# Weight-load signalling between SP's per-expert DMAs and Pool's high/low weight split, in a raw-Bass AdaLN, attention and top-p MoE block

A Trainium2 kernel in raw Bass, reviewed for correctness before it was run.

## The reference

~~~python
import numpy as np
import jax
import jax.numpy as jnp
def _softmax(x, axis=-1):
    return jax.nn.softmax(x, axis=axis)
def _gelu(x):
    return jax.nn.gelu(x, approximate=True)
def _silu(x):
    return jax.nn.silu(x)
def _sigmoid(x):
    return jax.nn.sigmoid(x)
def _layernorm(x, axis=-1, eps=1e-05):
    m = jnp.mean(x, axis=axis, keepdims=True)
    v = jnp.var(x, axis=axis, keepdims=True)
    return (x - m) / jnp.sqrt(v + eps)
def _scatter_add(tgt, idx, src, axis=0):
    return tgt.at[idx].add(src)
def _segment_sum(src, seg, n):
    return jax.ops.segment_sum(src, seg, n)
kernel_name = 'mk_adaln_d1_jaxref_r8_98fe88'
def setup_inputs(seed: int=0):
    np.random.seed(seed)
    _w = jnp.asarray
    def _L0_attn_setup():
        import jax, jax.numpy as jnp
        import numpy as np
        EMBED_DIM = 256
        NUM_HEADS = 16
        NUM_KV_HEADS = 4
        HEAD_DIM = EMBED_DIM // NUM_HEADS
        KV_DIM = NUM_KV_HEADS * HEAD_DIM
        B, N = (2, 256)
        RMS_EPS = float(jnp.finfo(jnp.float32).eps)
        L2_EPS = 1e-12
        def _rms_norm(t):
            ms = jnp.mean(t * t, axis=-1, keepdims=True)
            return t * jax.lax.rsqrt(ms + RMS_EPS)
        key = jax.random.key(seed)
        ks = jax.random.split(key, 5)
        s = EMBED_DIM ** (-0.5)
        return {'x': jax.random.normal(ks[0], (B, N, EMBED_DIM), dtype=jnp.float32), 'Wq': jax.random.normal(ks[1], (EMBED_DIM, EMBED_DIM), dtype=jnp.float32) * s, 'Wk': jax.random.normal(ks[2], (KV_DIM, EMBED_DIM), dtype=jnp.float32) * s, 'Wv': jax.random.normal(ks[3], (KV_DIM, EMBED_DIM), dtype=jnp.float32) * s, 'Wo': jax.random.normal(ks[4], (EMBED_DIM, EMBED_DIM), dtype=jnp.float32) * s}
    _L0_attn_in = _L0_attn_setup()
    def _L0_ffn_setup():
        import jax, jax.numpy as jnp
        import numpy as np
        TOP_P = 0.9
        S, B, H, I, E = (256, 4, 256, 512, 8)
        def _top_p_weights(probs, top_p):
            order = jnp.argsort(-probs, axis=-1)
            sp = jnp.take_along_axis(probs, order, axis=-1)
            cum = jnp.cumsum(sp, axis=-1)
            exceed = cum > top_p
            first_idx = jnp.argmax(exceed, axis=-1)
            first = jnp.arange(probs.shape[-1])[None, :] == first_idx[:, None]
            keep = ~exceed | first
            kept = jnp.where(keep, sp, 0.0)
            t_idx = jnp.arange(probs.shape[0])[:, None]
            return jnp.zeros_like(probs).at[t_idx, order].set(kept)
        key = jax.random.key(seed)
        ks = jax.random.split(key, 5)
        scale = 0.02
        return {'hidden_states': jax.random.normal(ks[0], (S, B, H), dtype=jnp.float32), 'router_w': jax.random.normal(ks[1], (E, H), dtype=jnp.float32) * scale, 'gate_w': jax.random.normal(ks[2], (E, I, H), dtype=jnp.float32) * scale, 'up_w': jax.random.normal(ks[3], (E, I, H), dtype=jnp.float32) * scale, 'down_w': jax.random.normal(ks[4], (E, H, I), dtype=jnp.float32) * scale}
    _L0_ffn_in = _L0_ffn_setup()
    _L0_c = _w((lambda *s: np.random.randn(*s).astype(np.float32) * 0.05)(4, 256))
    _L0_wmod = _w((lambda *s: np.random.randn(*s).astype(np.float32) * 0.05)(256, 6 * 256) * 256 ** (-0.5))
    _d = {'L0_attn_x': _L0_attn_in['x'], 'L0_attn_Wq': _L0_attn_in['Wq'], 'L0_attn_Wk': _L0_attn_in['Wk'], 'L0_attn_Wv': _L0_attn_in['Wv'], 'L0_attn_Wo': _L0_attn_in['Wo'], 'L0_ffn_router_w': _L0_ffn_in['router_w'], 'L0_ffn_gate_w': _L0_ffn_in['gate_w'], 'L0_ffn_up_w': _L0_ffn_in['up_w'], 'L0_ffn_down_w': _L0_ffn_in['down_w'], 'L0_c': _L0_c, 'L0_wmod': _L0_wmod}
    _x0 = _d['L0_attn_x']
    _d['L0_attn_x'] = jax.random.normal(jax.random.fold_in(jax.random.key(seed), 1), (4, 512, 256), dtype=_x0.dtype)
    del _x0
    return _d
def reference(L0_attn_x, L0_attn_Wq, L0_attn_Wk, L0_attn_Wv, L0_attn_Wo, L0_ffn_router_w, L0_ffn_gate_w, L0_ffn_up_w, L0_ffn_down_w, L0_c, L0_wmod):
    def _L0_attn_ref(x, Wq, Wk, Wv, Wo):
        import jax, jax.numpy as jnp
        import numpy as np
        EMBED_DIM = 256
        NUM_HEADS = 16
        NUM_KV_HEADS = 4
        HEAD_DIM = EMBED_DIM // NUM_HEADS
        KV_DIM = NUM_KV_HEADS * HEAD_DIM
        B, N = (2, 256)
        RMS_EPS = float(jnp.finfo(jnp.float32).eps)
        L2_EPS = 1e-12
        def _rms_norm(t):
            ms = jnp.mean(t * t, axis=-1, keepdims=True)
            return t * jax.lax.rsqrt(ms + RMS_EPS)
        Bb, Nn, C = x.shape
        scale = HEAD_DIM ** (-0.5)
        rep = NUM_HEADS // NUM_KV_HEADS
        q = jnp.einsum('bnc,oc->bno', x, Wq).reshape(Bb, Nn, NUM_HEADS, HEAD_DIM).transpose(0, 2, 1, 3)
        k = jnp.einsum('bnc,oc->bno', x, Wk).reshape(Bb, Nn, NUM_KV_HEADS, HEAD_DIM).transpose(0, 2, 1, 3)
        v = jnp.einsum('bnc,oc->bno', x, Wv).reshape(Bb, Nn, NUM_KV_HEADS, HEAD_DIM).transpose(0, 2, 1, 3)
        q = _rms_norm(q)
        k = _rms_norm(k)
        k = jnp.repeat(k, rep, axis=1)
        v = jnp.repeat(v, rep, axis=1)
        attn = jnp.einsum('bhqd,bhkd->bhqk', q, k) * scale
        attn = jax.nn.softmax(attn, axis=-1)
        y = jnp.einsum('bhqk,bhkd->bhqd', attn, v)
        vn = v / jnp.maximum(jnp.linalg.norm(v, axis=-1, keepdims=True), L2_EPS)
        y = y - jnp.sum(y * vn, axis=-1, keepdims=True) * vn
        y = y.transpose(0, 2, 1, 3).reshape(Bb, Nn, C)
        return jnp.einsum('bnc,oc->bno', y, Wo)
    def _L0_ffn_ref(hidden_states, router_w, gate_w, up_w, down_w):
        import jax, jax.numpy as jnp
        import numpy as np
        TOP_P = 0.9
        S, B, H, I, E = (256, 4, 256, 512, 8)
        def _top_p_weights(probs, top_p):
            order = jnp.argsort(-probs, axis=-1)
            sp = jnp.take_along_axis(probs, order, axis=-1)
            cum = jnp.cumsum(sp, axis=-1)
            exceed = cum > top_p
            first_idx = jnp.argmax(exceed, axis=-1)
            first = jnp.arange(probs.shape[-1])[None, :] == first_idx[:, None]
            keep = ~exceed | first
            kept = jnp.where(keep, sp, 0.0)
            t_idx = jnp.arange(probs.shape[0])[:, None]
            return jnp.zeros_like(probs).at[t_idx, order].set(kept)
        s, b, h = hidden_states.shape
        x = hidden_states.reshape(-1, h)
        probs = jax.nn.softmax(x @ router_w.T, axis=-1)
        w = _top_p_weights(probs, TOP_P)
        out = jnp.zeros_like(x)
        n_exp = router_w.shape[0]
        for e in range(n_exp):
            g = jax.nn.silu(x @ gate_w[e].T)
            u = x @ up_w[e].T
            y = g * u @ down_w[e].T
            out = out + y * w[:, e:e + 1]
        return out.reshape(s, b, h)
    x = L0_attn_x
    mod = (_silu(L0_c) @ L0_wmod).reshape(L0_c.shape[0], 6, 1, -1)
    sa, ca, ga, sb, cb, gb = (mod[:, 0], mod[:, 1], mod[:, 2], mod[:, 3], mod[:, 4], mod[:, 5])
    ga = (2 * (ga >= 0) - 1) * jnp.maximum(jnp.abs(ga), 0.25)
    gb = (2 * (gb >= 0) - 1) * jnp.maximum(jnp.abs(gb), 0.25)
    h = _layernorm(x, axis=-1) * (1 + ca) + sa
    x = x + ga * _L0_attn_ref(h, L0_attn_Wq, L0_attn_Wk, L0_attn_Wv, L0_attn_Wo)
    h = _layernorm(x, axis=-1) * (1 + cb) + sb
    x = x + gb * _L0_ffn_ref(h, L0_ffn_router_w, L0_ffn_gate_w, L0_ffn_up_w, L0_ffn_down_w)
    return x
_drawn_inputs = setup_inputs
def setup_inputs(seed=0):
    import zlib
    import numpy as np
    out = dict(_drawn_inputs(seed))
    spreads = {}
    factors = {'L0_attn_Wq': 3.025,
     'L0_attn_Wk': 3.022,
     'L0_ffn_router_w': 8.0,
     'L0_ffn_gate_w': 8.0,
     'L0_ffn_up_w': 8.0,
     'L0_ffn_down_w': 8.0}
    for name, (base, spread) in spreads.items():
        noise = np.random.default_rng([zlib.crc32(name.encode()), seed]).standard_normal(out[name].shape)
        drawn = base * np.exp(spread * noise) if base else spread * noise
        out[name] = jnp.asarray(drawn.astype(out[name].dtype))
    for name, factor in factors.items():
        out[name] = (out[name] * factor).astype(out[name].dtype)
    return out
~~~

## The kernel before

This version failed with a semaphore race:

~~~text
SemaphoreRace: Pool (I-146) waits for semaphore $104 w_loaded >= 16, which can be met by SP (I-75) (incremented it to 16) and also by SP (I-77) (incremented it to 48): on hardware the wait may pass after either.
~~~

~~~python
from contextlib import ExitStack
import concourse.bass as bass
import concourse.mybir as mybir
F32 = mybir.dt.float32
F32R = mybir.dt.float32r
BF16 = mybir.dt.bfloat16
ALU = mybir.AluOpType
ACT = mybir.ActivationFunctionType
AX = mybir.AxisListType
P = 128
LN_EPS = 1e-5
RMS_EPS = 1.1920928955078125e-07
L2_EPS_SQUARED = 1e-24
TOP_P = 0.9
GATE_LEAST = 0.25
SHIFT_A, SCALE_A, GATE_A, SHIFT_B, SCALE_B, GATE_B = range(6)
def adaln_block(nc, x, wqT, wkT, wvT, woT, routerT, gateT, upT, downT, cT, wmod, out):
    B, N, C = x.shape
    KC = C // P
    TT = N // P
    NT = B * TT
    T = B * N
    KV = wkT.shape[1]
    QKV = C + 2 * KV
    D = 16
    H = C // D
    G = KV // D
    R = H // G
    HG = H + G
    ALLH = H + 2 * G
    E, _, I = gateT.shape
    KI = I // P
    TERMS = 6
    QW = TERMS * D
    ATT_SCALE = float(D) ** -0.5
    UNITS = G * TT * 2
    YROWS = 32
    CH = N
    NCH = T // CH
    TPC = CH // P
    ctx = ExitStack()
    with ctx:
        def sb(name, shape, dt=F32):
            return ctx.enter_context(nc.sbuf_tensor(name, shape, dt))
        def sem(name):
            return ctx.enter_context(nc.semaphore(name))
        x_all = sb("x_all", [P, NT, C])
        h2_hi = sb("h2_hi", [P, KC, T], F32R)
        h2_lo = sb("h2_lo", [P, KC, T], F32R)
        logits = sb("logits", [P, NT, E])
        moe_w = sb("moe_w", [P, NT, E])
        gate_rows = sb("gate_rows", [P, 2 * B, C])
        mod_cols = sb("mod_cols", [P, 4, KC, B])
        ident = sb("ident", [P, P])
        ident_b = sb("ident_b", [P, P], BF16)
        minus_half = sb("minus_half", [P, TT * ALLH])
        w_in = [sb(f"w_in{n}", [P, I * KC]) for n in range(3)]
        w_hi = [[sb(f"w_hi0_{n}", [P, I * KC], F32R) for n in range(3)]]
        w_lo = [[sb(f"w_lo0_{n}", [P, I * KC], F32R) for n in range(3)]]
        idle = sb("idle", [P, 1])
        tie = sb("tie", [P, E, E])
        attention_only = ctx.enter_context(ExitStack())
        keep = ctx
        def sb(name, shape, dt=F32):
            return attention_only.enter_context(nc.sbuf_tensor(name, shape, dt))
        w_qkv = sb("w_qkv", [P, KC, QKV])
        w_o = sb("w_o", [P, KC, C])
        w_r = sb("w_r", [P, KC, E])
        w_mod = sb("w_mod", [P, KC, 6 * C])
        silu_c = sb("silu_c", [P, KC, B])
        silu_t = sb("silu_t", [P, KC, B])
        silu_wide = sb("silu_wide", [P, KC, B, P])
        stats = sb("stats", [P, TT, 6])
        mean_var = sb("mean_var", [P, TT, 2])
        rstd = sb("rstd", [P, TT])
        var_eps = sb("var_eps", [P, TT])
        idle_v = sb("idle_v", [P, 1])
        xhat = sb("xhat", [P, TT, C])
        hT = sb("hT", [P, KC, N])
        mods = sb("mods", [P, 4, KC])
        qkv = sb("qkv", [P, TT, QKV])
        squares = sb("squares", [P, QKV])
        norms = sb("norms", [P, TT, ALLH])
        rnorm = sb("rnorm", [P, TT, ALLH])
        qkn = sb("qkn", [P, HG * D])
        rest = sb("rest", [P, HG * D])
        q6 = sb("q6", [P, H, TERMS, D], BF16)
        k6 = sb("k6", [P, G, TERMS, D], BF16)
        vn = sb("vn", [P, TT, G, D])
        v_aug = sb("v_aug", [P, TT, G, YROWS])
        qT = sb("qT", [QW, H, N], BF16)
        kT = sb("kT", [QW, G, N], BF16)
        probs = sb("probs", [P, 3, R, N])
        yT = sb("yT", [P, 2, N])
        rden = sb("rden", [P, TT, R])
        yn = sb("yn", [P, TT, R, D])
        prod = sb("prod", [P, TT, R, D])
        dots = sb("dots", [P, TT, R])
        y_nat = sb("y_nat", [P, TT, C])
        att = sb("att", [P, C])
        attention_only.close()
        def sb(name, shape, dt=F32):
            return ctx.enter_context(nc.sbuf_tensor(name, shape, dt))
        w_hi.append([sb(f"w_hi1_{n}", [P, I * KC], F32R) for n in range(3)])
        w_lo.append([sb(f"w_lo1_{n}", [P, I * KC], F32R) for n in range(3)])
        a_hi = sb("a_hi", [P, 2, KI, CH], F32R)
        a_lo = sb("a_lo", [P, 2, KI, CH], F32R)
        a_full = sb("a_full", [P, 2, CH])
        silu_g = sb("silu_g", [P, 2, CH])
        acc = sb("acc", [P, NT, C])
        rt_max = sb("rt_max", [P, NT])
        rt_sum = sb("rt_sum", [P, NT])
        rt_p = sb("rt_p", [P, NT, E])
        rt_gt = sb("rt_gt", [P, NT, E, E])
        rt_ge = sb("rt_ge", [P, NT, E, E])
        rt_before = sb("rt_before", [P, NT, E])
        psS = ctx.enter_context(nc.psum_tensor("psS", [P, 2, 2, 512], F32))
        psY = ctx.enter_context(nc.psum_tensor("psY", [P, 2, 512], F32))
        psM = ctx.enter_context(nc.psum_tensor("psM", [P, 2, 512], F32))
        psM_b = psM[:, :, :].bitcast(BF16)
        c_in, x_in, wmod_in, wattn_in, w_loaded, y_out = map(sem, "c_in x_in wmod_in wattn_in w_loaded y_out".split())
        zeroed, consts, silu_step, silu_done, modc_ps, modc_done, modr_ps, gate_copied, gate_step, modr_done = map(
            sem, "zeroed consts silu_step silu_done modc_ps modc_done modr_ps gate_copied gate_step modr_done".split())
        (mods_done, bn_done, ln_stats, ln_eps, ln_rstd, xhat_done, xT_ps, hT_done, qkv_ps, qkv_sb, squared, sq_sum, norm_eps,
         rnorm_done, qkn_done, v_done, q_hi, rest_done, q_mid, split_done, tr_ps, trq_done, trk_done, tr_done, scores,
         probs_done, pv_done, y_ps, y_sb, yback_ps, rden_done, yn_done, prod_done, dots_done, along_done, y_done, yT2_ps,
         yT2_done, o_ps, o_gated, x2_done, h2f_done, h2hi_done, h2_done, logit_ps, logit_done) = map(sem, (
            "mods_done bn_done ln_stats ln_eps ln_rstd xhat_done xT_ps hT_done qkv_ps qkv_sb squared sq_sum norm_eps "
            "rnorm_done qkn_done v_done q_hi rest_done q_mid split_done tr_ps trq_done trk_done tr_done scores "
            "probs_done pv_done y_ps y_sb yback_ps rden_done yn_done prod_done dots_done along_done y_done yT2_ps "
            "yT2_done o_ps o_gated x2_done h2f_done h2hi_done h2_done logit_ps logit_done").split())
        idle_done, idle_v_done = sem("idle_done"), sem("idle_v_done")
        (rt_step, rt_exp, rt_mask, w_rounded, w_ready, gate_ps, up_ps, silu_ready, a_ready, a_rounded, a_split, down_ps,
         acc_done, acc_zero, out_step, out_ready) = map(sem, (
            "rt_step rt_exp rt_mask w_rounded w_ready gate_ps up_ps silu_ready a_ready a_rounded a_split down_ps "
            "acc_done acc_zero out_step out_ready").split())
        block = ctx.enter_context(nc.Block())
        def settle(pool, before):
            pool.wait_ge(idle_done, before)
            pool.tensor_tensor(idle[:, :], minus_half[:, 0:1], minus_half[:, 0:1], ALU.mult).then_inc(idle_done, 1)
        def settle_v(dve, before):
            dve.wait_ge(idle_v_done, before)
            dve.memset(idle_v[:, :], 0.0).then_inc(idle_v_done, 1)
        w_src = [w.rearrange("e (k p) n -> e p k n", p=P) for w in (gateT, upT, downT)]
        def bank(tt):
            return psS[:, tt // 2, tt % 2, :]
        def down_bank(n, tp):
            return (psY, psM)[n % 2][:, tp // 2, (tp % 2) * C:(tp % 2 + 1) * C]
        @block.sync
        def _(sp):
            sp.dma_start(silu_c[:, :, :], cT.rearrange("(k p) b -> p k b", p=P)).then_inc(c_in, 16)
            sp.dma_start(x_all[:, 0:TT, :], x[0].rearrange("(t p) c -> p t c", p=P)).then_inc(x_in, 16)
            sp.dma_start(w_mod[:, :, :], wmod.rearrange("(k p) n -> p k n", p=P)).then_inc(wmod_in, 16)
            for w, (a, z) in ((wqT, (0, C)), (wkT, (C, C + KV)), (wvT, (C + KV, QKV))):
                sp.dma_start(w_qkv[:, :, a:z], w.rearrange("(k p) n -> p k n", p=P)).then_inc(wattn_in, 16)
            sp.dma_start(w_o[:, :, :], woT.rearrange("(k p) n -> p k n", p=P)).then_inc(wattn_in, 16)
            sp.dma_start(w_r[:, :, :], routerT.rearrange("(k p) n -> p k n", p=P)).then_inc(wattn_in, 16)
            for b in range(1, B):
                sp.dma_start(x_all[:, b * TT:(b + 1) * TT, :],
                             x[b].rearrange("(t p) c -> p t c", p=P)).then_inc(x_in, 16)
            with sp.Fori(0, E) as e:
                sp.wait_ge(w_ready, e * 3)
                for n in range(3):
                    sp.dma_start(w_in[n][:, :].rearrange("p (k n) -> p k n", k=w_src[n].shape[2]),
                                 w_src[n][e]).then_inc(w_loaded, 16)
            for b in range(B):
                sp.wait_ge(out_ready, (b + 1) * TT)
                sp.dma_start(out[b].rearrange("(t p) c -> p t c", p=P), acc[:, b * TT:(b + 1) * TT, :]).then_inc(y_out, 16)
            sp.wait_ge(y_out, 16 * B)
        @block.gpsimd
        def _(pool):
            pool.memset(ident[:, :], 0.0).then_inc(zeroed, 1)
            pool.memset(ident_b[:, :], 0.0).then_inc(zeroed, 1)
            pool.memset(v_aug[:, :, :, D:YROWS], 0.0).then_inc(zeroed, 1)
            pool.memset(tie[:, :, :], 1.0).then_inc(zeroed, 1)
            pool.wait_ge(zeroed, 4)
            for m in (ident, ident_b):
                pool.affine_select(out=m[:, :], in_=m[:, :], compare_op=ALU.not_equal, fill=1.0, base=0,
                                   pattern=[[-1, P]], channel_multiplier=1).then_inc(consts, 1)
            pool.affine_select(out=tie[:, :, :], in_=tie[:, :, :], compare_op=ALU.is_gt, fill=0.0, base=0,
                               pattern=[[1, E], [-1, E]], channel_multiplier=0).then_inc(consts, 1)
            pool.memset(minus_half[:, :], -0.5).then_inc(consts, 1)
            pool.memset(v_aug[:, :, :, D:D + 1], 1.0).then_inc(consts, 1)
            pool.wait_ge(consts, 5)
            def layer_rstd(b, n):
                pool.wait_ge(ln_eps, b * 2 + n + 1)
                pool.tensor_tensor(rstd[:, :], var_eps[:, :], minus_half[:, 0:TT], ALU.pow).then_inc(ln_rstd, 1)
            def split_weights(e, half):
                for n in range(3):
                    pool.wait_ge(w_loaded, e * 48 + 16 * (n + 1))
                    settle(pool, B * KC + e * 3 + n)
                    pool.tensor_copy(w_hi[half][n][:, :], w_in[n][:, :]).then_inc(w_rounded, 1)
                    pool.wait_ge(w_rounded, e * 3 + n + 1)
                    pool.tensor_tensor(w_lo[half][n][:, :], w_in[n][:, :], w_hi[half][n][:, :].bitcast(F32),
                                       ALU.subtract).then_inc(w_ready, 1)
            with pool.Fori(0, B) as b:
                layer_rstd(b, 0)
                pool.wait_ge(norm_eps, b * 2 + 2)
                pool.tensor_tensor(rnorm[:, :, :].rearrange("p t h -> p (t h)"),
                                   norms[:, :, :].rearrange("p t h -> p (t h)"),
                                   minus_half[:, :], ALU.pow).then_inc(rnorm_done, 1)
                layer_rstd(b, 1)
                for k in range(KC):
                    pool.wait_ge(h2f_done, b * KC + k + 1)
                    settle(pool, b * KC + k)
                    pool.tensor_copy(h2_hi[:, k, bass.ds(b * N, N)], hT[:, k, :]).then_inc(h2hi_done, 1)
            split_weights(0, 0)
            pool.wait_ge(logit_done, B)
            pool.memset(acc[:, :, :], 0.0).then_inc(acc_zero, 1)
            split_weights(1, 1)
            with pool.Fori(1, E // 2) as e2:
                for half in range(2):
                    pool.wait_ge(down_ps, (2 * e2 + half - 1) * NCH * 2)
                    split_weights(2 * e2 + half, half)
        @block.scalar
        def _(act):
            act.wait_ge(c_in, 16)
            act.activation(silu_t[:, :, :], silu_c[:, :, :], ACT.Exp, scale=-1.0).then_inc(silu_step, 1)
            def modulate(b, n):
                for k in range(KC):
                    act.wait_ge(xT_ps, (b * 2 + n) * KC + k + 1)
                    if k == 0 and n == 0:
                        act.wait_ge(mods_done, b + 1)
                        act.wait_ge(h2_done, b * KC)
                        act.wait_ge(logit_ps, b)
                    if k == 0 and n == 1:
                        act.wait_ge(qkv_ps, (b + 1) * TT)
                    act.activation(hT[:, k, :], psM[:, k, :], ACT.Identity, bias=mods[:, 2 * n, k:k + 1],
                                   scale=mods[:, 2 * n + 1, k:k + 1]).then_inc(h2f_done if n else hT_done, 1)
            with act.Fori(0, B) as b:
                modulate(b, 0)
                for tt in range(TT):
                    act.wait_ge(qkv_ps, b * TT + tt + 1)
                    if tt == 0:
                        act.wait_ge(v_done, b * TT * 2)
                    act.copy(qkv[:, tt, :], bank(tt)[:, 0:QKV]).then_inc(qkv_sb, 1)
                for tt in range(TT):
                    act.wait_ge(qkn_done, b * TT + tt + 1)
                    act.wait_ge(tr_ps, 3 * (b * TT + tt))
                    qn = qkn[:, 0:H * D].rearrange("p (h o d) -> p h o d", o=1, d=D)
                    kn = qkn[:, H * D:].rearrange("p (h o d) -> p h o d", o=1, d=D)
                    act.copy(q6[:, :, 0:3, :], qn.broadcast_to([P, H, 3, D])).then_inc(q_hi, 1)
                    act.copy(k6[:, :, 0:4:3, :], kn.broadcast_to([P, G, 2, D])).then_inc(q_hi, 1)
                    act.copy(k6[:, :, 5:6, :], kn).then_inc(q_hi, 1)
                    qr = rest[:, 0:H * D].rearrange("p (h o d) -> p h o d", o=1, d=D)
                    kr = rest[:, H * D:].rearrange("p (h o d) -> p h o d", o=1, d=D)
                    act.wait_ge(rest_done, 2 * (b * TT + tt + 1))
                    act.copy(q6[:, :, 3:5, :], qr.broadcast_to([P, H, 2, D])).then_inc(q_mid, 1)
                    act.copy(k6[:, :, 1:5:3, :], kr.broadcast_to([P, G, 2, D])).then_inc(q_mid, 1)
                    act.wait_ge(tr_ps, 3 * (b * TT + tt) + 2)
                    act.copy(qT[:, 8:16, tt * P:(tt + 1) * P],
                             psM_b[0:QW, 1, :].rearrange("p (h t) -> p h t", h=8)).then_inc(tr_done, 1)
                for u in range(UNITS):
                    gk, pair = u // 2, u % 2
                    act.wait_ge(scores, b * UNITS + u + 1)
                    if pair == 0:
                        act.wait_ge(pv_done, b * TT * G + (gk - 2 if gk >= 3 else 0))
                    act.activation(probs[:, gk % 3, 2 * pair:2 * pair + 2, :], psS[:, u % 2, :, :], ACT.Exp,
                                   scale=ATT_SCALE).then_inc(probs_done, 1)
                for k in range(KC):
                    act.wait_ge(yT2_ps, b * KC + k + 1)
                    act.copy(yT[:, k, :], psM[:, k, :]).then_inc(yT2_done, 1)
                modulate(b, 1)
            act.wait_ge(rt_step, 2)
            act.activation(rt_p[:, :, :], rt_p[:, :, :], ACT.Exp).then_inc(rt_exp, 1)
            with act.Fori(0, E) as e:
                for n in range(NCH):
                    for i in range(KI):
                        m = e * NCH * KI + n * KI + i
                        act.wait_ge(gate_ps, m + 1)
                        act.wait_ge(a_ready, m - 1) if n or i > 1 else act.wait_ge(a_ready, e * NCH * KI)
                        act.activation(silu_g[:, i % 2, :], psS[:, 0, i % 2, :], ACT.Silu).then_inc(silu_ready, 1)
                        act.wait_ge(a_ready, m + 1)
                        if i == 0:
                            act.wait_ge(down_ps, e * NCH * 2 + 2 * (n - 1)) if n >= 2 else act.wait_ge(down_ps, e * NCH * 2)
                        act.copy(a_hi[:, n % 2, i, :], a_full[:, i % 2, :]).then_inc(a_rounded, 1)
        @block.vector
        def _(dve):
            dve.wait_ge(silu_step, 1)
            dve.tensor_scalar(silu_t[:, :, :], silu_t[:, :, :], 1.0, None, ALU.add).then_inc(silu_step, 1)
            dve.wait_ge(silu_step, 2)
            dve.reciprocal(silu_t[:, :, :], silu_t[:, :, :]).then_inc(silu_step, 1)
            dve.wait_ge(silu_step, 3)
            dve.tensor_tensor(silu_c[:, :, :], silu_c[:, :, :], silu_t[:, :, :], ALU.mult).then_inc(silu_step, 1)
            dve.wait_ge(silu_step, 4)
            dve.tensor_copy(silu_wide[:, :, :, :], silu_c[:, :, :].rearrange("p k (b o) -> p k b o", o=1).broadcast_to(
                [P, KC, B, P])).then_inc(silu_done, 1)
            dve.wait_ge(modc_ps, 1)
            for n in range(4):
                dve.tensor_scalar(mod_cols[:, n, :, :], psM[:, 0, n * KC * B:(n + 1) * KC * B].rearrange(
                    "p (k b) -> p k b", b=B), float(n % 2), None, ALU.add).then_inc(modc_done, 1)
            for m in range(2 * B):
                sign, size = rest[:, 0:C], squares[:, 0:C]
                dve.wait_ge(modr_ps, m + 1)
                dve.tensor_copy(att[:, :], psY[:, m % 2, 0:C]).then_inc(gate_copied, 1)
                dve.wait_ge(gate_copied, m + 1)
                dve.tensor_scalar(size, att[:, :], -1.0, GATE_LEAST, ALU.mult, ALU.max).then_inc(gate_step, 1)
                dve.tensor_scalar(sign, att[:, :], 0.0, 2.0, ALU.is_ge, ALU.mult).then_inc(gate_step, 1)
                dve.wait_ge(gate_step, 3 * m + 2)
                dve.tensor_tensor(size, size, att[:, :], ALU.max).then_inc(gate_step, 1)
                dve.wait_ge(gate_step, 3 * m + 3)
                dve.scalar_tensor_tensor(out=gate_rows[:, m, :], in0=sign, scalar=1.0, in1=size,
                                         op0=ALU.subtract, op1=ALU.mult).then_inc(modr_done, 1)
            dve.wait_ge(modc_done, 4)
            dve.wait_ge(modr_done, 2 * B)
            dve.wait_ge(x_in, 16 * B)
            def x_tile(b, tt):
                return x_all[:, bass.ds(b * TT + tt, 1), :].rearrange("p o c -> p (o c)")
            def normalise(b, n):
                if n:
                    dve.wait_ge(x2_done, (b + 1) * TT)
                    settle_v(dve, b * 3 + 1)
                for tt in range(TT):
                    dve.bn_stats(stats[:, tt, :], x_tile(b, tt)).then_inc(bn_done, 1)
                dve.wait_ge(bn_done, (b * 2 + n + 1) * TT)
                settle_v(dve, b * 3 + 2 * n)
                for tt in range(TT):
                    dve.bn_aggr(mean_var[:, tt, :], stats[:, tt, :]).then_inc(ln_stats, 1)
                dve.wait_ge(ln_stats, (b * 2 + n + 1) * TT)
                dve.tensor_scalar(var_eps[:, :], mean_var[:, :, 1], LN_EPS, None, ALU.add).then_inc(ln_eps, 1)
                dve.wait_ge(ln_rstd, b * 2 + n + 1)
                for tt in range(TT):
                    dve.tensor_scalar(xhat[:, tt, :], x_tile(b, tt), mean_var[:, tt, 0:1], rstd[:, tt:tt + 1],
                                      ALU.subtract, ALU.mult).then_inc(xhat_done, 1)
            with dve.Fori(0, B) as b:
                dve.wait_ge(h2f_done, b * KC)
                dve.tensor_copy(mods[:, :, :], mod_cols[:, :, :, bass.ds(b, 1)].rearrange(
                    "p n k o -> p n (k o)")).then_inc(mods_done, 1)
                normalise(b, 0)
                for tt in range(TT):
                    dve.wait_ge(qkv_sb, b * TT + tt + 1)
                    dve.tensor_tensor(squares[:, :], qkv[:, tt, :], qkv[:, tt, :], ALU.mult).then_inc(squared, 1)
                    dve.wait_ge(squared, b * TT + tt + 1)
                    dve.tensor_reduce(norms[:, tt, :], squares[:, :].rearrange("p (h d) -> p h d", d=D), AX.X,
                                      ALU.add).then_inc(sq_sum, 1)
                    dve.wait_ge(sq_sum, b * TT + tt + 1)
                dve.tensor_scalar(norms[:, :, 0:HG], norms[:, :, 0:HG], 1.0 / D, RMS_EPS,
                                  ALU.mult, ALU.add).then_inc(norm_eps, 1)
                dve.tensor_scalar(norms[:, :, HG:ALLH], norms[:, :, HG:ALLH], L2_EPS_SQUARED, None,
                                  ALU.max).then_inc(norm_eps, 1)
                dve.wait_ge(rnorm_done, b + 1)
                for tt in range(TT):
                    m = b * TT + tt
                    rn = rnorm[:, tt, :].rearrange("p (h o) -> p h o", o=1)
                    dve.tensor_tensor(qkn[:, :].rearrange("p (h d) -> p h d", d=D),
                                      qkv[:, tt, 0:HG * D].rearrange("p (h d) -> p h d", d=D),
                                      rn[:, 0:HG, :].broadcast_to([P, HG, D]), ALU.mult).then_inc(qkn_done, 1)
                    v = qkv[:, tt, HG * D:].rearrange("p (h d) -> p h d", d=D)
                    dve.tensor_tensor(vn[:, tt, :, :], v, rn[:, HG:, :].broadcast_to([P, G, D]),
                                      ALU.mult).then_inc(v_done, 1)
                    if tt == 0:
                        dve.wait_ge(pv_done, b * TT * G)
                    dve.tensor_copy(v_aug[:, tt, :, 0:D], v).then_inc(v_done, 1)
                    qn = qkn[:, 0:H * D].rearrange("p (h d) -> p h d", d=D)
                    kn = qkn[:, H * D:].rearrange("p (h d) -> p h d", d=D)
                    qr = rest[:, 0:H * D].rearrange("p (h d) -> p h d", d=D)
                    kr = rest[:, H * D:].rearrange("p (h d) -> p h d", d=D)
                    dve.wait_ge(qkn_done, m + 1)
                    dve.wait_ge(q_hi, 3 * (m + 1))
                    dve.tensor_tensor(qr, qn, q6[:, :, 0, :], ALU.subtract).then_inc(rest_done, 1)
                    dve.tensor_tensor(kr, kn, k6[:, :, 0, :], ALU.subtract).then_inc(rest_done, 1)
                    dve.wait_ge(rest_done, 2 * (m + 1))
                    dve.wait_ge(q_mid, 2 * (m + 1))
                    dve.tensor_tensor(q6[:, :, 5, :], qr, q6[:, :, 3, :], ALU.subtract).then_inc(split_done, 1)
                    dve.tensor_tensor(k6[:, :, 2, :], kr, k6[:, :, 1, :], ALU.subtract).then_inc(split_done, 1)
                    dve.wait_ge(tr_ps, 3 * m + 1)
                    dve.tensor_copy(qT[:, 0:8, tt * P:(tt + 1) * P],
                                    psM_b[0:QW, 0, :].rearrange("p (h t) -> p h t", h=8)).then_inc(trq_done, 1)
                    dve.wait_ge(tr_ps, 3 * m + 3)
                    dve.tensor_copy(kT[:, :, tt * P:(tt + 1) * P],
                                    psM_b[0:QW, 0, 0:G * P].rearrange("p (h t) -> p h t", h=G)).then_inc(trk_done, 1)
                for g in range(G):
                    m = b * G + g
                    dve.wait_ge(pv_done, (m + 1) * TT)
                    dve.tensor_copy(yT[:, g % 2, :], psY[:, g % 2, :]).then_inc(y_sb, 1)
                    dve.wait_ge(yback_ps, m + 1)
                    back = psM[:, g % 2, :].rearrange("p (t r w) -> p t r w", t=TT, r=R)
                    dve.reciprocal(rden[:, :, :], back[:, :, :, D]).then_inc(rden_done, 1)
                    dve.wait_ge(rden_done, m + 1)
                    dve.tensor_tensor(yn[:, :, :, :], back[:, :, :, 0:D],
                                      rden[:, :, :].rearrange("p t (r o) -> p t r o", o=1).broadcast_to([P, TT, R, D]),
                                      ALU.mult).then_inc(yn_done, 1)
                    dve.wait_ge(yn_done, m + 1)
                    vb = vn[:, :, g:g + 1, :].broadcast_to([P, TT, R, D])
                    dve.tensor_tensor(prod[:, :, :, :], yn[:, :, :, :], vb, ALU.mult).then_inc(prod_done, 1)
                    dve.wait_ge(prod_done, m + 1)
                    dve.tensor_reduce(dots[:, :, :], prod[:, :, :, :], AX.X, ALU.add).then_inc(dots_done, 1)
                    dve.wait_ge(dots_done, m + 1)
                    dve.tensor_tensor(prod[:, :, :, :], vb,
                                      dots[:, :, :].rearrange("p t (r o) -> p t r o", o=1).broadcast_to([P, TT, R, D]),
                                      ALU.mult).then_inc(along_done, 1)
                    dve.wait_ge(along_done, m + 1)
                    dve.tensor_tensor(y_nat[:, :, g * R * D:(g + 1) * R * D].rearrange("p t (r d) -> p t r d", d=D),
                                      yn[:, :, :, :], prod[:, :, :, :], ALU.subtract).then_inc(y_done, 1)
                ga = gate_rows[:, bass.ds(b, 1), :].rearrange("p o c -> p (o c)")
                for tt in range(TT):
                    dve.wait_ge(o_ps, b * TT + tt + 1)
                    if tt:
                        dve.wait_ge(x2_done, b * TT + tt)
                    dve.tensor_tensor(att[:, :], bank(tt)[:, 0:C], ga, ALU.mult).then_inc(o_gated, 1)
                    dve.wait_ge(o_gated, b * TT + tt + 1)
                    dve.tensor_tensor(x_tile(b, tt), x_tile(b, tt), att[:, :], ALU.add).then_inc(x2_done, 1)
                normalise(b, 1)
                for k in range(KC):
                    dve.wait_ge(h2hi_done, b * KC + k + 1)
                    dve.tensor_tensor(h2_lo[:, k, bass.ds(b * N, N)], hT[:, k, :],
                                      h2_hi[:, k, bass.ds(b * N, N)].bitcast(F32), ALU.subtract).then_inc(h2_done, 1)
                dve.wait_ge(logit_ps, b + 1)
                dve.tensor_copy(logits[:, bass.ds(b * TT, TT), :],
                                psY[:, 0, 0:TT * E].rearrange("p (t e) -> p t e", e=E)).then_inc(logit_done, 1)
            dve.wait_ge(logit_done, B)
            dve.wait_ge(consts, 5)
            dve.tensor_reduce(rt_max[:, :], logits[:, :, :], AX.X, ALU.max).then_inc(rt_step, 1)
            dve.wait_ge(rt_step, 1)
            wide = lambda v: v.rearrange("p (t o) -> p t o", o=1).broadcast_to([P, NT, E])
            dve.tensor_tensor(rt_p[:, :, :], logits[:, :, :], wide(rt_max[:, :]), ALU.subtract).then_inc(rt_step, 1)
            dve.wait_ge(rt_exp, 1)
            dve.tensor_reduce(rt_sum[:, :], rt_p[:, :, :], AX.X, ALU.add).then_inc(rt_step, 1)
            dve.wait_ge(rt_step, 3)
            dve.reciprocal(rt_sum[:, :], rt_sum[:, :]).then_inc(rt_step, 1)
            dve.wait_ge(rt_step, 4)
            dve.tensor_tensor(rt_p[:, :, :], rt_p[:, :, :], wide(rt_sum[:, :]), ALU.mult).then_inc(rt_step, 1)
            dve.wait_ge(rt_step, 5)
            other = rt_p[:, :, :].rearrange("p t (o e) -> p t o e", o=1).broadcast_to([P, NT, E, E])
            own = rt_p[:, :, :].rearrange("p t (e o) -> p t e o", o=1).broadcast_to([P, NT, E, E])
            ties = tie[:, :, :].rearrange("p (o e) j -> p o e j", o=1).broadcast_to([P, NT, E, E])
            dve.tensor_tensor(rt_ge[:, :, :, :], other, own, ALU.is_ge).then_inc(rt_step, 1)
            dve.tensor_tensor(rt_gt[:, :, :, :], other, own, ALU.is_gt).then_inc(rt_step, 1)
            dve.wait_ge(rt_step, 7)
            dve.tensor_tensor(rt_ge[:, :, :, :], rt_ge[:, :, :, :], ties, ALU.mult).then_inc(rt_step, 1)
            dve.wait_ge(rt_step, 8)
            dve.tensor_tensor(rt_gt[:, :, :, :], rt_gt[:, :, :, :], rt_ge[:, :, :, :], ALU.max).then_inc(rt_step, 1)
            dve.wait_ge(rt_step, 9)
            dve.tensor_tensor(rt_gt[:, :, :, :], rt_gt[:, :, :, :], other, ALU.mult).then_inc(rt_step, 1)
            dve.wait_ge(rt_step, 10)
            dve.tensor_reduce(rt_before[:, :, :], rt_gt[:, :, :, :], AX.X, ALU.add).then_inc(rt_step, 1)
            dve.wait_ge(rt_step, 11)
            dve.scalar_tensor_tensor(out=moe_w[:, :, :], in0=rt_before[:, :, :], scalar=TOP_P, in1=rt_p[:, :, :],
                                     op0=ALU.is_le, op1=ALU.mult).then_inc(rt_step, 1)
            dve.wait_ge(rt_step, 12)
            dve.wait_ge(acc_zero, 1)
            def accumulate(e, n, before):
                for tp in range(TPC):
                    t = n * TPC + tp
                    dve.wait_ge(down_ps, 2 * before + tp // 2 + 1)
                    dve.scalar_tensor_tensor(
                        out=acc[:, t, :], in0=down_bank(n, tp), scalar=moe_w[:, t, bass.ds(e, 1)],
                        in1=acc[:, t, :], op0=ALU.mult, op1=ALU.add).then_inc(acc_done, 1)
            with dve.Fori(0, E) as e:
                dve.wait_ge(acc_done, e * NCH * TPC)
                for n in range(NCH):
                    for i in range(KI):
                        m = e * NCH * KI + n * KI + i
                        dve.wait_ge(silu_ready, m + 1)
                        dve.wait_ge(up_ps, m + 1)
                        dve.tensor_tensor(a_full[:, i % 2, :], psS[:, 1, i % 2, :], silu_g[:, i % 2, :],
                                          ALU.mult).then_inc(a_ready, 1)
                        dve.wait_ge(a_ready, m + 1)
                        dve.wait_ge(a_rounded, m + 1)
                        dve.tensor_tensor(a_lo[:, n % 2, i, :], a_full[:, i % 2, :],
                                          a_hi[:, n % 2, i, :].bitcast(F32), ALU.subtract).then_inc(a_split, 1)
                        if i == KI - 2 and n:
                            accumulate(e, n - 1, e * NCH + n - 1)
                accumulate(e, NCH - 1, e * NCH + NCH - 1)
            dve.wait_ge(acc_done, E * NCH * TPC)
            for t in range(NT):
                dve.tensor_tensor(acc[:, t, :], acc[:, t, :], gate_rows[:, B + t // TT, :], ALU.mult).then_inc(out_step, 1)
                dve.wait_ge(out_step, t + 1)
                dve.tensor_tensor(acc[:, t, :], acc[:, t, :], x_all[:, t, :], ALU.add).then_inc(out_ready, 1)
        @block.tensor
        def _(pe):
            pe.wait_ge(wmod_in, 16)
            pe.wait_ge(silu_step, 4)
            for n, m in enumerate((SHIFT_A, SCALE_A, SHIFT_B, SCALE_B)):
                for k in range(KC):
                    for j in range(KC):
                        mm = pe.matmul(psM[:, 0, (n * KC + k) * B:(n * KC + k + 1) * B],
                                       w_mod[:, j, m * C + k * P:m * C + (k + 1) * P], silu_c[:, j, :],
                                       start=j == 0, stop=j == KC - 1)
            mm.then_inc(modc_ps, 1)
            pe.wait_ge(silu_done, 1)
            for m in range(2 * B):
                if m >= 2:
                    pe.wait_ge(gate_copied, m - 1)
                at = (GATE_A, GATE_B)[m // B] * C
                for j in range(KC):
                    mm = pe.matmul(psY[:, m % 2, 0:C], silu_wide[:, j, m % B, :], w_mod[:, j, at:at + C],
                                   start=j == 0, stop=j == KC - 1)
                mm.then_inc(modr_ps, 1)
            pe.wait_ge(consts, 5)
            pe.wait_ge(modc_done, 4)
            pe.wait_ge(gate_copied, 2 * B)
            pe.wait_ge(wattn_in, 80)
            def turn_x(b, n):
                pe.wait_ge(xhat_done, (b * 2 + n + 1) * TT)
                pe.wait_ge(yT2_done, (b + 1) * KC) if n else pe.wait_ge(h2f_done, b * KC)
                for k in range(KC):
                    for tt in range(TT):
                        mm = pe.transpose(psM[:, k, tt * P:(tt + 1) * P], xhat[:, tt, k * P:(k + 1) * P], ident[:, :])
                    mm.then_inc(xT_ps, 1)
            def turn_heads(dst, src, heads):
                for j, h in enumerate(heads):
                    mm = pe.transpose(dst[0:QW, j * P:(j + 1) * P], src[:, h, :, :].rearrange("p a d -> p (a d)"),
                                      ident_b[:, :])
                return mm
            with pe.Fori(0, B) as b:
                turn_x(b, 0)
                pe.wait_ge(hT_done, (b + 1) * KC)
                pe.wait_ge(o_gated, b * TT)
                for tt in range(TT):
                    for k in range(KC):
                        mm = pe.matmul(bank(tt)[:, 0:QKV], hT[:, k, tt * P:(tt + 1) * P], w_qkv[:, k, :],
                                       start=k == 0, stop=k == KC - 1)
                    mm.then_inc(qkv_ps, 1)
                for tt in range(TT):
                    m = b * TT + tt
                    pe.wait_ge(split_done, 2 * (m + 1))
                    pe.wait_ge(q_hi, 3 * (m + 1))
                    if tt:
                        pe.wait_ge(trk_done, m)
                        pe.wait_ge(tr_done, m)
                    turn_heads(psM_b[:, 0, :], q6, range(0, 8)).then_inc(tr_ps, 1)
                    turn_heads(psM_b[:, 1, :], q6, range(8, 16)).then_inc(tr_ps, 1)
                    pe.wait_ge(trq_done, m + 1)
                    turn_heads(psM_b[:, 0, :], k6, range(G)).then_inc(tr_ps, 1)
                pe.wait_ge(trk_done, (b + 1) * TT)
                pe.wait_ge(tr_done, (b + 1) * TT)
                pe.wait_ge(v_done, 2 * (b + 1) * TT)
                def score(u):
                    gk, pair = u // 2, u % 2
                    g, kt = gk // TT, gk % TT
                    if u < 2:
                        pe.wait_ge(qkv_sb, (b + 1) * TT)
                    else:
                        pe.wait_ge(probs_done, b * UNITS + u - 1)
                    for j in range(2):
                        mm = pe.matmul(psS[:, u % 2, j, :], kT[:, g, kt * P:(kt + 1) * P],
                                       qT[:, g * R + 2 * pair + j, :], start=True, stop=True)
                    mm.then_inc(scores, 1)
                def turn_y(g):
                    pe.wait_ge(y_sb, b * G + g + 1)
                    if g >= 2:
                        pe.wait_ge(yn_done, b * G + g - 1)
                    for tt in range(TT):
                        mm = pe.transpose(psM[:, g % 2, tt * P:(tt + 1) * P], yT[:, g % 2, tt * P:(tt + 1) * P],
                                          ident[:, :])
                    mm.then_inc(yback_ps, 1)
                score(0)
                score(1)
                for gk in range(G * TT):
                    g, kt = gk // TT, gk % TT
                    if gk + 1 < G * TT:
                        score(2 * gk + 2)
                        score(2 * gk + 3)
                    if kt == 0:
                        pe.wait_ge(y_sb, b * G + (g - 1 if g >= 2 else 0))
                        pe.wait_ge(logit_done, b)
                    pe.wait_ge(probs_done, b * UNITS + 2 * gk + 2)
                    for r in range(R):
                        mm = pe.matmul(psY[r * YROWS:(r + 1) * YROWS, g % 2, :], v_aug[:, kt, g, :],
                                       probs[:, gk % 3, r, :], start=kt == 0, stop=kt == TT - 1)
                    mm.then_inc(pv_done, 1)
                    if kt == 1 and g:
                        turn_y(g - 1)
                turn_y(G - 1)
                pe.wait_ge(y_done, (b + 1) * G)
                for k in range(KC):
                    for tt in range(TT):
                        mm = pe.transpose(psM[:, k, tt * P:(tt + 1) * P], y_nat[:, tt, k * P:(k + 1) * P], ident[:, :])
                    mm.then_inc(yT2_ps, 1)
                pe.wait_ge(yT2_done, (b + 1) * KC)
                pe.wait_ge(probs_done, (b + 1) * UNITS)
                for tt in range(TT):
                    for k in range(KC):
                        mm = pe.matmul(bank(tt)[:, 0:C], yT[:, k, tt * P:(tt + 1) * P], w_o[:, k, :],
                                       start=k == 0, stop=k == KC - 1)
                    mm.then_inc(o_ps, 1)
                turn_x(b, 1)
                pe.wait_ge(h2f_done, (b + 1) * KC)
                pe.wait_ge(y_sb, (b + 1) * G)
                for tt in range(TT):
                    for k in range(KC):
                        mm = pe.matmul(psY[:, 0, tt * E:(tt + 1) * E], hT[:, k, tt * P:(tt + 1) * P], w_r[:, k, :],
                                       start=k == 0, stop=k == KC - 1)
                mm.then_inc(logit_ps, 1)
            pe.wait_ge(h2_done, B * KC)
            pe.wait_ge(o_gated, B * TT)
            pe.wait_ge(logit_done, B)
            def gate_up(e, half, n, i):
                m = e * NCH * KI + n * KI + i
                for part, (ps, ready) in enumerate(((psS[:, 0, i % 2, :], gate_ps), (psS[:, 1, i % 2, :], up_ps))):
                    used = silu_ready if part == 0 else a_ready
                    pe.wait_ge(used, e * NCH * KI if n == 0 and i < 2 else m - 1)
                    at = 0
                    for k in range(KC):
                        cols = slice(k * I + i * P, k * I + (i + 1) * P)
                        hi, lo = w_hi[half][part][:, cols], w_lo[half][part][:, cols]
                        tok = slice(n * CH, (n + 1) * CH)
                        for w, v in ((hi, h2_hi[:, k, tok]), (hi, h2_lo[:, k, tok]), (lo, h2_hi[:, k, tok])):
                            mm = pe.matmul(ps, w, v, start=at == 0, stop=at == 3 * KC - 1)
                            at += 1
                    mm.then_inc(ready, 1)
            def down(e, half, n):
                step = e * NCH + n
                pe.wait_ge(a_split, (step + 1) * KI)
                pe.wait_ge(acc_done, e * NCH * TPC if n < 2 else (step - 1) * TPC)
                for tp in range(TPC):
                    tok = slice(tp * P, (tp + 1) * P)
                    at = 0
                    for i in range(KI):
                        hi, lo = (w[half][2][:, i * C:(i + 1) * C] for w in (w_hi, w_lo))
                        for v, w in ((a_hi[:, n % 2, i, tok], hi), (a_hi[:, n % 2, i, tok], lo), (a_lo[:, n % 2, i, tok], hi)):
                            mm = pe.matmul(down_bank(n, tp), v, w, start=at == 0, stop=at == 3 * KI - 1)
                            at += 1
                    if tp % 2:
                        mm.then_inc(down_ps, 1)
            with pe.Fori(0, E // 2) as e2:
                for half in range(2):
                    e = 2 * e2 + half
                    pe.wait_ge(w_ready, 3 * e + 3)
                    for n in range(NCH):
                        for i in range(KI):
                            gate_up(e, half, n, i)
                            if i == 1 and n:
                                down(e, half, n - 1)
                    down(e, half, NCH - 1)
_INS = ["x", "wqT", "wkT", "wvT", "woT", "routerT", "gateT", "upT", "downT", "cT", "wmod"]
def kernel(L0_attn_x, L0_attn_Wq, L0_attn_Wk, L0_attn_Wv, L0_attn_Wo, L0_ffn_router_w, L0_ffn_gate_w, L0_ffn_up_w,
           L0_ffn_down_w, L0_c, L0_wmod):
    import concourse.bacc as bacc
    import numpy as np
    from concourse.bass_utils import run_bass_kernel_spmd
    turned = [np.swapaxes(w, -1, -2) for w in (L0_attn_Wq, L0_attn_Wk, L0_attn_Wv, L0_attn_Wo, L0_ffn_router_w,
                                               L0_ffn_gate_w, L0_ffn_up_w, L0_ffn_down_w, L0_c)]
    arrays = dict(zip(_INS, map(np.ascontiguousarray, [L0_attn_x, *turned, L0_wmod])))
    nc = bacc.Bacc("TRN2", target_bir_lowering=False, num_devices=1)
    args = [nc.dram_tensor(k, v.shape, mybir.dt.from_np(v.dtype), kind="ExternalInput").ap() for k, v in arrays.items()]
    out = nc.dram_tensor("out", arrays["x"].shape, mybir.dt.from_np(arrays["x"].dtype), kind="ExternalOutput").ap()
    adaln_block(nc, *args, out)
    return run_bass_kernel_spmd(nc, [arrays], core_ids=[0]).results[0]["out"]
~~~

## The change

The block streams each expert's gate, up and down weights into three staging buffers on SP, and Pool splits each buffer into a high and a low float32r part for the tensor engine. Each staging buffer now has its own load semaphore, so Pool's wait names exactly the DMA that filled that buffer. Pool can start on the gate weights without waiting for the other two loads. Everything else in the block stays as it was.

~~~diff
--- before.py
+++ after.py
@@ -117,9 +117,10 @@
         psS = ctx.enter_context(nc.psum_tensor("psS", [P, 2, 2, 512], F32))
         psY = ctx.enter_context(nc.psum_tensor("psY", [P, 2, 512], F32))
         psM = ctx.enter_context(nc.psum_tensor("psM", [P, 2, 512], F32))
         psM_b = psM[:, :, :].bitcast(BF16)
-        c_in, x_in, wmod_in, wattn_in, w_loaded, y_out = map(sem, "c_in x_in wmod_in wattn_in w_loaded y_out".split())
+        c_in, x_in, wmod_in, wattn_in, y_out = map(sem, "c_in x_in wmod_in wattn_in y_out".split())
+        w_loaded = [sem(f"w_loaded{n}") for n in range(3)]
         zeroed, consts, silu_step, silu_done, modc_ps, modc_done, modr_ps, gate_copied, gate_step, modr_done = map(
             sem, "zeroed consts silu_step silu_done modc_ps modc_done modr_ps gate_copied gate_step modr_done".split())
         (mods_done, bn_done, ln_stats, ln_eps, ln_rstd, xhat_done, xT_ps, hT_done, qkv_ps, qkv_sb, squared, sq_sum, norm_eps,
          rnorm_done, qkn_done, v_done, q_hi, rest_done, q_mid, split_done, tr_ps, trq_done, trk_done, tr_done, scores,
@@ -161,9 +162,9 @@
             with sp.Fori(0, E) as e:
                 sp.wait_ge(w_ready, e * 3)
                 for n in range(3):
                     sp.dma_start(w_in[n][:, :].rearrange("p (k n) -> p k n", k=w_src[n].shape[2]),
-                                 w_src[n][e]).then_inc(w_loaded, 16)
+                                 w_src[n][e]).then_inc(w_loaded[n], 16)
             for b in range(B):
                 sp.wait_ge(out_ready, (b + 1) * TT)
                 sp.dma_start(out[b].rearrange("(t p) c -> p t c", p=P), acc[:, b * TT:(b + 1) * TT, :]).then_inc(y_out, 16)
             sp.wait_ge(y_out, 16 * B)
@@ -186,9 +187,9 @@
                 pool.wait_ge(ln_eps, b * 2 + n + 1)
                 pool.tensor_tensor(rstd[:, :], var_eps[:, :], minus_half[:, 0:TT], ALU.pow).then_inc(ln_rstd, 1)
             def split_weights(e, half):
                 for n in range(3):
-                    pool.wait_ge(w_loaded, e * 48 + 16 * (n + 1))
+                    pool.wait_ge(w_loaded[n], e * 16 + 16)
                     settle(pool, B * KC + e * 3 + n)
                     pool.tensor_copy(w_hi[half][n][:, :], w_in[n][:, :]).then_inc(w_rounded, 1)
                     pool.wait_ge(w_rounded, e * 3 + n + 1)
                     pool.tensor_tensor(w_lo[half][n][:, :], w_in[n][:, :], w_hi[half][n][:, :].bitcast(F32),
~~~

## The check

The check is the build for the chip, then a run in the instruction-level simulator with its race detector on. The run must end, and the outputs must be finite and agree with the reference within bounds. The ways it can end:

A. it passes
B. a data race: two accesses to the same memory (SBUF, PSUM or DRAM) that nothing orders, a PSUM bank conflict among them
C. a semaphore race: a wait that different increments can meet, or an increment or clear that is not ordered with a wait and can change what the wait sees
D. deadlock or hang: instructions wait on each other for ever, whether the build finds the cycle, the simulator stops, or the run times out
E. NaN or inf turns up in an output or on the way
F. wrong values: finite, but they differ from the reference by more than the check allows
G. a read of memory that was never written or still holds another tile's data, or an access out of bounds
H. the build refuses the kernel: no space, an operand or instruction that the hardware rules do not allow, or a check of the builder such as low-precision accumulation
I. the chip stops the program with an error

## The review, before the run

**Changed semaphores.** `w_loaded[n]` receives one 16-count DMA per expert, so it stands at 16(e+1) after expert e. Pool waits for `e * 16 + 16`.

Expert e+1's DMA on the same semaphore is issued only after `sp.wait_ge(w_ready, e * 3)` with the next e. That count needs all three `w_lo` subtractions of expert e, and each follows Pool's wait on its own `w_loaded[n]`. The chain is DMA e, Pool wait, `w_ready`, SP wait, DMA e+1, so one increment can meet each wait. The same chain protects `w_in[n]` from being overwritten while it is read.

No use of the old single semaphore remains. About 82 semaphores are allocated, under the 256 on the core, of which some are reserved.

**Other DMA semaphores.** `x_in` (64), `wattn_in` (80) and `y_out` (64) are waited only at their totals, so completion order does not matter.

**Pool counters.** `settle` uses 0..7 in the batch loop, then `B * KC + e * 3 + n` from 8 upward, without gaps. `w_rounded` is waited at `e*3+n+1`, and PE waits `w_ready` at `3*e+3`.

**Weight slots.** Pool refills slot `half` after `down_ps >= (e-1)*8`. That count is reached by the last down projection of expert e-2, the slot's previous user.

**SBUF reuse after `attention_only.close()`.** This area deserves the least trust, because the MoE half lies past the wait that failed before.
- `w_hi1`/`w_lo1` cover roughly `w_qkv` through part of `xhat`. Pool writes them after `pool.wait_ge(logit_done, B)`, which follows the last PE and DVE use.
- `acc` covers part of `kT` and `probs`. It has the same guard.
- `rt_*` lies inside `probs`. DVE has waited on every `pv_done` and on `logit_ps`.
- `a_hi` covers `xhat`, `hT`, `qkv` and the norm buffers. ACT writes it after `a_ready`, which comes after DVE's `logit_ps` and `h2hi_done` waits.
- `a_lo`, `a_full` and `silu_g` cover `q6`, `v_aug`, `qT` and `kT`. All are ordered through PE and the first `gate_ps`/`up_ps`.

The total is about 188 KB per partition, which fits.

**PSUM.** psS, psY and psM fill all 8 banks.
- Gate and up banks alternate with i. PE waits for `silu_ready` and `a_ready` at m-1, which releases the use at m-2.
- Down steps alternate psY and psM. The wait `(step - 1) * TPC` releases step-2, and for n<2 the wait `e*NCH*TPC` is equal or stricter.
- Two tp groups share a bank. As the Trainium skill's PSUM page says, a starting matmul clears the bank's written bits but not its data. The first group is already complete, and DVE reads only after the odd tp signals.

**Deadlock.** ACT at (n, i=0) needs down step n-2, which PE issues at gate_up(n-1, 1), before gate_up(n, 0). DVE's accumulate(n-1) sits at i=2 of n, after PE's down(n-1) at i=1. Across experts, down(e-1, 3) precedes gate_up(e, 0, 0). No cycle appears.

**Same-engine hazards.** `a_full` is rewritten at m after DVE waited on its own `a_ready` and on ACT's `a_rounded`. `acc` tiles repeat only across experts, behind `acc_done >= e*16`. The router steps run 1 to 12 with a wait before each dependent read.

**Values.**
- Modulation order, the +1 on scales and the gate floor match the reference.
- The six bf16 terms pair hi·hi, hi·mid, hi·lo, mid·hi, mid·mid and lo·hi.
- The softmax skips the max, but scores are bounded near 4.
- The denominator is column 16 of `v_aug`.
- Top-p keeps an expert whose preceding mass is at most 0.9, with index tie-break, as the reference does.
- The three float32r products drop only lo·lo.
- A token whose cumulative mass lies within about 1e-6 of 0.9 could flip an expert. Over 2048 tokens this is unlikely.

**Uninitialised reads.** `acc` is zeroed before use, and the padding columns of `v_aug` are zeroed. Every MoE buffer is written before it is read.

**Build.** The edit adds no new instruction form or operand shape.

Chances: A 74%, B 6%, C 6%, D 3%, E 1%, F 6%, G 1%, H 2%, I 1%.

Forecast: A

## The result

The version passed the check.

## Why

The earlier run gives the cause. SP issued three DMAs per expert, all with `.then_inc(w_loaded, 16)` and with no wait between them. Pool's first wait was `w_loaded >= 16`, and the tool named two increments that could meet it, one to 16 and one to 48. By the counts these are the first and the third load of expert 0.

A count of 16 on the shared semaphore does not show that the first load has finished. The Trainium skill's page "DMA: Bandwidth & Descriptors" says that completion is not first-in first-out per issuing engine. It adds that DMAs in flight together should not share a semaphore. The change gives each staging buffer its own, and the new version passes.

**One increment per wait.** `w_loaded[n]` gets 16 per expert, so it is 16 after expert 0 and 128 after expert 7. Pool waits for `e * 16 + 16`. Separate semaphores alone would not suffice if expert e+1's load could overlap Pool's wait for expert e.

`sp.wait_ge(w_ready, e * 3)` prevents that. At trip e+1 it needs 3(e+1) increments, so all three subtractions of expert e are finished, and each follows Pool's wait on its own load. The same line keeps `w_in[n]` from being overwritten while Pool reads it. With that wait weakened to `(e - 1) * 3`, two loads of one buffer could be in flight on one semaphore, and a load could overwrite data still being split (not run).

**Weight slots.** Each expert raises `down_ps` by 4 × 2 = 8. Before refilling a slot for expert e, Pool waits for (e-1)·8, the end of expert e-2, which used the slot last. A target 8 lower would let Pool overwrite weights the tensor engine still reads (not run).

**Reused SBUF.** The MoE buffers lie over closed attention buffers. The last batch trip's `logit_done` increment gates Pool's first writes there: `pool.wait_ge(logit_done, B)` precedes both the zeroing of `acc` and `split_weights(1, 1)`. `split_weights(0, 0)` runs earlier, but it writes slot 0, which was allocated before the attention scope. Calling `split_weights(1, 1)` just ahead of that wait could write over `w_r` while the tensor engine's last router matmuls still read it (not run); by then `w_qkv`, `w_mod` and `xhat` have had their last use, since Pool has already waited for the last `h2f_done`.

**Activation slots and PSUM.** ACT rewrites `a_hi` slot n % 2 after `2 * (n - 1)` increments of the current expert, which covers the down step n-2. PE rewrites a down bank after `(step - 1) * TPC`, which covers step-2. Between experts both waits rise to the full total.

**Values.** The high/low split keeps three of the four products and drops only lo·lo. The pass shows that the result stays within the allowed bounds.

**Not settled.** The earlier run stopped at its first report, so it shows nothing about the rest of that version. The pass gives no margin for numerics or for tokens near the top-p threshold. Keeping one semaphore and waiting for `e * 48 + 48` each time should also leave one reading of the count, at the cost of overlap (not run).

## On a chip

Numerics on silicon stay open for a token close to the 0.9 threshold: a moved router probability could switch its expert. Nothing shown says how near the inputs come to that threshold, or how Pool's `ALU.pow` and the float32r products round on the chip.

## The review in hindsight

The forecast was right. The deciding step was to look past the split into three semaphores and close the loop across experts: "DMA e, Pool wait, `w_ready`, SP wait, DMA e+1, so one increment can meet each wait." That is what separates a real repair from one that moves the race to the next trip.

It also followed the code past the point where the earlier run had stopped, and named the overlaid SBUF as the place to trust least. Working out the overlays and the `logit_done` guard was the right use of effort there, since the earlier report could not vouch for that half. Its counts of 82 semaphores and of `down_ps` at 8 per expert hold when recomputed. Its 188 KB per partition is right for the MoE layout, but that is not the peak: the attention layout, with the same persistent buffers, takes about 201 KB. Both fit, so the conclusion stands.

## What to carry to other kernels

When several DMAs are in flight at once, give each buffer its own semaphore, or wait only for the total of all of them. An intermediate count can be met by a later DMA that finished first. After splitting a semaphore inside a loop, check the next trip too: if the consumer waits for each load on its own trip, then before it sends the next DMA on the same semaphore, the issuer must be ordered after the earlier DMA's full count or after the consumer's wait, and, if the DMA refills a buffer that compute instructions read, after the last of those reads. A run that stopped at one race says nothing about the code behind it, so count that code through again.
